# A change to a kernel

A Trainium2 kernel in raw Bass. Each change is traced through the code before it is run; then its result is given, and at the end why.

## The inputs

The reference program's inputs, by name, type and shape:

~~~text
L0_attn_hidden_states: float32 [16, 512, 128]
L0_attn_w_attn: float32 [384, 128]
L0_attn_b_attn: float32 [384]
L0_attn_w_proj: float32 [128, 128]
L0_attn_b_proj: float32 [128]
L0_ffn_Wg: float32 [128, 8]
L0_ffn_bg: float32 [8]
L0_ffn_W1: float32 [8, 128, 512]
L0_ffn_b1: float32 [8, 512]
L0_ffn_W2: float32 [8, 512, 128]
L0_ffn_b2: float32 [8, 128]
L1_attn_w_Q: float32 [128, 128]
L1_attn_w_K: float32 [128, 128]
L1_attn_w_V: float32 [128, 128]
L1_ffn_w_gate: float32 [352, 128]
L1_ffn_w_up: float32 [352, 128]
L1_ffn_w_down: float32 [128, 352]
~~~

## The kernel

This version passes the check below. Parts that the changes do not touch are left out, as marked.

~~~python
from contextlib import ExitStack
import concourse.bass as bass
from concourse import mybir
# ... lines 4 to 9 stand in the diff
ACT = mybir.ActivationFunctionType
X_AXIS = mybir.AxisListType.X
S = 512
TT = S // P
E = 128
H = 16
D = E // H
# ... lines 17 to 27 stand in the diff
QUADS = G * TT
UNITS = QUADS * HG
# ... lines 30 to 33 left out
        self.eng, self.number = eng, number
# ... lines 35 to 56 left out
def value(n):
    if not isinstance(n, Batch):
        return n
    scaled = n.loop.number if n.scale == 1 else n.loop.multiple(n.scale)
    if not n.offset:
        return scaled
    n.loop.eng.reg_add(n.loop.due, scaled, n.offset)
    return n.loop.due
def held(eng, n):
    if isinstance(n, Batch):
        eng.nop(nofuse=True)
def at(b):
    return b.loop.number + b.offset if isinstance(b, Batch) else b
# ... lines 70 to 75 stand in the diff
    def sb(self, name, shape, dt=F32):
        return self.ctx.enter_context(self.nc.sbuf_tensor(name, shape, dt))
    def sem(self, name):
        return self.ctx.enter_context(self.nc.semaphore(name))
def load_constants(nc, m, dram, NB):
    ctx = ExitStack()
# ... lines 82 to 98 stand in the diff
            nc.gpsimd.tensor_copy(m["expert_ids"][:, :], m["iota8"][:, :]).then_inc(set_, 1)
            for name in ("ident", "ident_bf"):
                nc.gpsimd.affine_select(out=m[name][:, :], in_=m[name][:, :], compare_op=ALU.not_equal, fill=1.0,
                                        base=0, pattern=[[-1, P]], channel_multiplier=1).then_inc(set_, 1)
# ... lines 103 to 126 stand in the diff
                sp.dma_start(m["x"][:, b, :].rearrange("p (t e) -> p t e", t=TT),
                             dram["x"][b].rearrange("(t p) e -> p t e", p=P)).then_inc(m["x_loaded"][min(b, 2)], 16)
# ... lines 129 to 144 left out
def attention(nc, m, psum, dram, NB, layer):
    causal = layer == 0
    wqk, wv = m[f"wqk{layer}"], m[f"wv{layer}"]
# ... lines 148 to 154 stand in the diff
        L = f"l{layer}_"
        sb = lambda name, shape, dt=F32: mem.sb(L + name, shape, dt)
        sem = lambda name: mem.sem(L + name)
        q_stack, k_stack, v_aug = m["q_stack"], m["k_stack"], m["v_aug"]
# ... lines 159 to 161 left out
        rstd = sb("rstd", [P, 4, TT])
# ... lines 163 to 173 stand in the diff
        if causal:
# ... lines 175 to 186 left out
        split_step = sem("split_step")
        parts_out = sem("parts_out")
        stacked = [sem(f"stacked{g}") for g in range(G)]
        s_mm = sem("s_mm")
        max_done = sem("max_done")
        rowmax_step = sem("rowmax_step")
        rowmaxT_mm = sem("rowmaxT_mm")
        rowmaxT_ready = sem("rowmaxT_ready")
        max_rows = sem("max_rows")
        st_mm = sem("st_mm")
        exp_done = sem("exp_done")
# ... lines 198 to 213 left out
        def bank_of(u):
            earlier = [v for v in range(u) if v % 3 == u % 3] or [v - UNITS for v in range(UNITS) if v % 3 == u % 3]
            return u % 3, earlier[-1] + 1
        first = lambda t: t * P if causal else 0
        keys = lambda t: (t + 1) * P if causal else S
        def misc_use(quad, i, runs):
            uses = {
                0: ("v", i + 1, 0), 1: ("max", i, 3), 2: ("out", i - 1, 3), 3: ("xnT", i + 2, 0),
                5: ("max", i + 1, 0), 6: ("out", i, 0), 7: ("qk", i + 2, 0), 8: ("qk", i + 2, 1),
                9: ("max", i + 1, 1), 10: ("out", i, 1), 13: ("max", i + 1, 2), 14: ("out", i, 2),
            }
            if causal:
                uses |= {11: ("attnT", i - 1, 0), 12: ("proj", i - 1, 0)}
            use = uses.get(quad)
            need = {0: runs["s"], 1: runs["e"], 2: runs["f"], 3: runs["p"], 5: runs["s"], 6: runs["e"],
                    7: runs["p"], 8: runs["p"], 9: runs["s"], 10: runs["e"], 11: runs["f"], 12: runs["f"],
                    13: runs["s"], 14: runs["e"]}
            return use if use and need[quad] else None
        def misc_read(use):
            kind, b, n = use
            return {"v": (v_ready, b + 1), "max": (rowmaxT_ready, b * G + n + 1), "out": (norm_step, (b * G + n + 1) * 2),
                    "xnT": (xnT_ready, b + 1), "qk": (qk_ready, b * 2 + n + 1), "attnT": (attnT_ready, b + 1),
                    "proj": (biased, b + 1)}[kind]
        def runs_of(i):
            return {"p": 0 <= i + 2 < NB, "s": 0 <= i + 1 < NB, "e": 0 <= i < NB, "f": 0 <= i - 1 < NB}
        def previous_use(quad, i, n):
            for back in range(1, 2 * QUADS):
                at, body = quad - back, i
                static = n
                if at < 0:
                    at, body, static = at + QUADS, i - 1, n - 1
                if at < 0 or static < -2:
                    return None
                if use := misc_use(at, body, runs_of(static)):
                    return use
            return None
# ... lines 250 to 256 left out
        def _(sp):
            def stack(b, n, g):
                sp.wait_ge(parts_out, value(32 * (b + 1)))
# ... lines 260 to 280 stand in the diff
                    stack(i + 1, n + 1, 3)
                if r["e"]:
                    max_out(i, n, 3)
                if r["s"]:
                    max_out(i + 1, n + 1, 0)
# ... lines 286 to 295 stand in the diff
                    stack(i + 2, n + 2, 1)
# ... lines 297 to 302 left out
        def _(pool):
# ... lines 304 to 324 left out
            def layernorm(b, n):
                pool.wait_ge(stats_done, value(2 * (b + 1)))
                held(pool, b)
                if n >= 1:
                    pool.wait_ge(xn_ready, value(b))
                    held(pool, b)
# ... lines 331 to 366 stand in the diff
                    split_max(i, n, 3)
# ... lines 368 to 388 left out
        @block.tensor
# ... lines 390 to 420 stand in the diff
# ... lines 421 to 429 left out
            def use_misc(use, n_use):
# ... lines 431 to 439 left out
                if kind == "v":
                    for t in range(TT):
                        last = nc.tensor.matmul(misc[:, t * P:(t + 1) * P], xnT[:, t * P:(t + 1) * P], wv[:, :],
# ... lines 443 to 453 stand in the diff
                        last = nc.tensor.transpose(misc[:, t * P:(t + 1) * P], oT[:, t * P:(t + 1) * P], ident[:, :])
# ... lines 455 to 466 left out
            def body(i, n):
# ... lines 468 to 489 stand in the diff
            def exp(b, n, quad, j):
                u = quad * HG + j
                c0 = first(quad % TT)
                act.wait_ge(st_mm, value(UNITS * b + u + 1))
                if n > 0 or quad >= 2:
                    act.wait_ge(pv_done, value(QUADS * b + quad - 1))
                nc.scalar.activation(probs[:, u % PSLOTS, c0:S], st_bank[bank_of(u)[0]][:, c0:S], ACT.Exp,
                                     scale=SCALE).then_inc(exp_done, 1)
            def read_misc(use, n_use):
                kind, b, k = use
                if kind == "xnT":
                    act.wait_ge(xnT_mm, value(b + 1))
                    if n_use >= 1:
                        act.wait_ge(v_mm, value(b))
                        act.wait_ge(qk_mm, value(2 * b))
                    nc.scalar.copy(xnT[:, :], misc[:, :]).then_inc(xnT_ready, 1)
# ... lines 506 to 512 stand in the diff
                    act.wait_ge(v_mm, b + 1)
                    if n_use >= 2:
                        act.wait_ge(pv_done, QUADS * (b - 1))
                    nc.scalar.copy(v_aug[n_use % 2][:, :, :, 0:D], misc[:, :].rearrange("p (t h d) -> p t h d", t=TT, h=H)
                                   ).then_inc(v_ready, 1)
# ... lines 518 to 526 stand in the diff
                        act.wait_ge(proj_mm, value(b))
                    nc.scalar.copy(attnT[:, :], misc[:, :]).then_inc(attnT_ready, 1)
            def take_out(b, n, g):
# ... lines 530 to 532 left out
                nc.scalar.copy(oT[:, :], pv_bank[:, :]).then_inc(oT_ready, 1)
            def body(i, n):
                r = runs_of(n)
# ... lines 536 to 547 stand in the diff
# ... lines 548 to 550 left out
        def _(dve):
# ... lines 552 to 557 left out
            def take_max(b, n, quad, j):
                g, t = divmod(quad, TT)
# ... lines 560 to 568 stand in the diff
                    nc.vector.tensor_tensor_reduce(scores, scores, m["mask_rows_q"][:, S - keys(t):S], 1.0, LOWEST,
                                                   ALU.add, ALU.max, rowmax[:, g % 2, c:c + 1]).then_inc(max_done, 1)
# ... lines 571 to 613 left out
            def body(i, n):
                r = runs_of(n)
                for quad in range(QUADS):
# ... lines 617 to 627 stand in the diff
# ... lines 628 to 633 left out
    base = LN_STEPS * b
# ... lines 635 to 655 left out
    last = nc.gpsimd.tensor_tensor(dst[:, :, :], dst[:, :, :], along_rows(r), ALU.mult)
# ... lines 657 to 663 left out
        last = nc.vector.bn_stats(stats[:, t, :], x[:, at(b), t * E:(t + 1) * E])
# ... lines 665 to 668 left out
        last = nc.vector.bn_aggr(mean_var[:, t, :], stats[:, t, :])
# ... lines 670 to 676 left out
        self.nc, self.step, self.rows, self.nblocks = nc, step, rows, nblocks
# ... lines 678 to 684 left out
    def largest(self, src, part=0, parts=1):
# ... lines 686 to 726 left out
TILE = 256
LANES = 4
# ... lines 729 to 737 left out
    ident = m["ident"]
# ... lines 739 to 746 left out
        mem = Mem(nc, ctx)
        sb = lambda name, shape, dt=F32: mem.sb("route_" + name, shape, dt)
# ... lines 749 to 761 left out
        in_step, before = sb("in_step", [P, NE]), sb("before", [P, NE], BF16)
# ... lines 763 to 767 left out
        earlier, ones = sb("earlier", [P, P], BF16), sb("ones", [P, P], BF16)
# ... lines 769 to 771 left out
        count, tiles, ends = sb("count", [P, NE]), sb("tiles", [P, NE]), sb("ends", [P, NE])
# ... lines 773 to 778 left out
        step, ratio_ready = sem("step"), sem("ratio_ready")
        rank_mm, slot_ready, scattered = sem("rank_mm"), sem("slot_ready"), [sem("scattered0"), sem("scattered1")]
        wT_mm, wT_ready, bias_mm, bias_added = sem("wT_mm"), sem("wT_ready"), sem("bias_mm"), sem("bias_added")
        count_mm, table, filled = sem("count_mm"), sem("table"), sem("filled")
# ... lines 783 to 1115 left out
def experts(nc, m, psum, dram, NB):
    ident = m["ident"]
    xT_bank, h_bank, y_bank = psum[0:2], psum[2:6], psum[6:8]
    NJ, SUB = expert_tiles(NB), TILE // P
    last_row = NE * routed_rows(NB) + (spare_tiles(NB) - 1) * TILE
    with ExitStack() as ctx:
        mem = Mem(nc, ctx)
        sb = lambda name, shape, dt=F32: mem.sb("experts_" + name, shape, dt)
        sem = lambda name: mem.sem("experts_" + name)
        rows = [sb(f"rows{k}", [P, SUB, E]) for k in range(LANES)]
# ... lines 1126 to 1246 left out
        self.at = {}
        count = {"s": 0, "t": 0}
# ... lines 1249 to 1268 left out
        for kind, k, offset in table:
# ... lines 1270 to 1273 left out
def layer_one(nc, m, psum, dram, NB, out):
    wqk, wv, x = m["wqk1"], m["wv1"], m["x"]
    ident, ident_bf = m["ident"], m["ident_bf"]
    s_banks, t_banks, pv_bank = psum[0:S_BANKS], psum[S_BANKS:S_BANKS + T_BANKS], psum[7]
    scratch = dram["scratch"]
# ... lines 1279 to 1302 left out
    at, due = uses.at, uses.due
    slots = range(FIRST, LAST)
    with ExitStack() as ctx:
        mem = Mem(nc, ctx)
        sb = lambda name, shape, dt=F32: mem.sb("l1_" + name, shape, dt)
        sem = lambda name: mem.sem("l1_" + name)
        q_stack, k_stack, v_aug = m["q_stack"], m["k_stack"], m["v_aug"]
        probs = sb("probs", [P, PSLOTS, S])
# ... lines 1311 to 1321 stand in the diff
        xn4, xq, xqT = sb("xn4", [P, TT * E]), sb("xq", [P, TT * E]), sb("xqT", [P, S])
# ... lines 1323 to 1325 left out
        s_mm, s_read, t_mm, t_read = sem("s_mm"), sem("s_read"), sem("t_mm"), sem("t_read")
        stats_done, ln_step, xn_ready = sem("stats_done"), sem("ln_step"), sem("xn_ready")
        split_step, parts_out = sem("split_step"), sem("parts_out")
        stacked = [sem(f"stacked{g}") for g in range(G)]
        rowmax_step, max_rows = sem("rowmax_step"), sem("max_rows")
# ... lines 1331 to 1343 left out
        def _(sp):
            def stack(b, g):
# ... lines 1346 to 1372 stand in the diff
                             result[:, b % 2, :].rearrange("p (t e) -> p t e", t=TT)).then_inc(stored[b % 2], 16)
# ... lines 1374 to 1386 left out
        def _(pool):
# ... lines 1388 to 1427 left out
            def normalise(b):
# ... lines 1429 to 1435 left out
# ... lines 1436 to 1467 stand in the diff
                                        ALU.add).then_inc(x_done, 1)
# ... lines 1469 to 1533 left out
        def _(pe):
# ... lines 1535 to 1539 left out
            def t_bank(key):
                p = at[key]
                if p >= T_BANKS:
                    pe.wait_ge(t_read, p - T_BANKS + 1)
                return t_banks[p % T_BANKS]
# ... lines 1545 to 1566 stand in the diff
                pe.wait_ge(t_read, at[("exp", a, HG - 1)] + 1)
                if quad == 0:
                    pe.wait_ge(t_read, at[("v", b, 0)] + 1)
# ... lines 1570 to 1585 left out
            def values(b):
                bank = t_bank(("v", b, 0))
                for t in range(TT):
                    last = nc.tensor.matmul(bank[:, t * P:(t + 1) * P], xnT[:, t * P:(t + 1) * P], wv[:, :],
# ... lines 1590 to 1599 stand in the diff
                for t in range(TT):
                    last = nc.tensor.transpose(bank[:, t * P:(t + 1) * P], oT[:, t * P:(t + 1) * P], ident[:, :])
# ... lines 1602 to 1626 left out
            def down(b, half):
# ... lines 1628 to 1635 left out
# ... lines 1636 to 1643 stand in the diff
# ... lines 1644 to 1649 left out
                            if kind == "xqT":
# ... lines 1651 to 1660 stand in the diff
# ... lines 1661 to 1669 left out
        def _(act):
# ... lines 1671 to 1673 left out
            def exp(a, j):
                bank = written(("exp", a, j))
                if a >= 2:
                    act.wait_ge(pv_done, a - 1)
                nc.scalar.activation(probs[:, (a * HG + j) % PSLOTS, :], bank[:, :], ACT.Exp, scale=SCALE).then_inc(t_read, 1)
            def read(kind, b, k):
                bank = written((kind, b, k))
                if kind == "xnT":
                    if b >= 1:
                        act.wait_ge(t_mm, at[("v", b - 1, 0)] + 1)
                        act.wait_ge(t_mm, at[("qk", b - 1, 1)] + 1)
# ... lines 1685 to 1691 stand in the diff
                        act.wait_ge(pv_done, QUADS * (b - 1))
                    nc.scalar.copy(v_aug[b % 2][:, :, :, 0:D], bank[:, :].rearrange("p (t h d) -> p t h d", t=TT, h=H)
# ... lines 1694 to 1701 stand in the diff
                    nc.scalar.copy(xqT[:, :], bank[:, :]).then_inc(t_read, 1)
# ... lines 1703 to 1750 left out
        def _(dve):
# ... lines 1752 to 1754 left out
            def take_max(a, j):
                b, quad = divmod(a, QUADS)
# ... lines 1757 to 1764 stand in the diff
# ... lines 1765 to 1842 left out
def build(nc, ins, out, NB):
    with ExitStack() as ctx:
        mem = Mem(nc, ctx)
        dram = dict(ins)
# ... lines 1847 to 1857 stand in the diff
            "bqk0": mem.sb("bqk0", [P, 2]), "bv0": mem.sb("bv0", [P, E]), "bp0": mem.sb("bp0", [P, E]),
            "wqk1": mem.sb("wqk1", [P, 2, E]), "wv1": mem.sb("wv1", [P, E]),
            "w_gate_e": mem.sb("w_gate_e", [P, 8]), "bg": mem.sb("bg", [P, 8]),
# ... lines 1861 to 1868 stand in the diff
        m["tile_row"], m["tile_expert"] = (mem.sb(n, [P, expert_tiles(NB) + LANES], I32) for n in ("tile_row", "tile_expert"))
# ... lines 1870 to 1882 left out
        layer_one(nc, m, psum, dram, NB, out)
# ... lines 1884 to 1890 stand in the diff
# ... lines 1891 to 1903 left out
def kernel(**inputs):
# ... lines 1905 to 1908 left out
    ins = {k: nc.dram_tensor(f"in_{k}", list(v.shape), mybir.dt.from_np(v.dtype), kind="ExternalInput").ap()
# ... lines 1910 to 1914 left out
~~~

## The check

Each version is built for the chip and then run in the instruction-level simulator with its race detector on. The run must end, and the outputs must be finite and agree with the reference within bounds. A version can fail by a data race, a semaphore race, a deadlock, NaN or inf, wrong values, a read of memory that it has not written, or a refusal by the build. The simulator fills memory that was never written with NaN and refuses most reads of bytes that still belong to an earlier tile.

## Change 1, to the kernel above

~~~diff
--- before.py
+++ after.py
@@ -4,6 +4,7 @@
 P = 128
 F32 = mybir.dt.float32
 BF16 = mybir.dt.bfloat16
+F32R = mybir.dt.float32r
 U32 = mybir.dt.uint32
 I32 = mybir.dt.int32
 ALU = mybir.AluOpType
@@ -17,11 +18,14 @@
 G = 4
 HG = H // G
 VW = 32
-PARTS = 3
-STACK = PARTS * PARTS * D
-MAXROW = 96
+PARTS = 2
+HALF = P // 2
+SLAB = PARTS * D
+ZEROROW = PARTS * SLAB
+MAXROW = ZEROROW + 1
+STACK_DMAS = 8
+MAX_DMAS = 2 * PARTS
 SCALE = float(D) ** -0.5
-MINUS_ONES = -(1.0 + 0xBF80 * 2.0 ** -23)
 MASKED = -1e30
 LOWEST = -3.4028234663852886e38
 EPS = 1e-5
@@ -70,6 +74,25 @@
 def over_batches(eng, first, end, body, by=2):
     for n in range(first, end):
         body(n, n)
+def stacked_rows(stack, j, g, end):
+    low = HALF * (j % 2)
+    return stack[low:low + end, 2 * g + j // 2, :].bitcast(F32R)
+def stack_parts(sp, stacks, scratch, g, stacked):
+    for which, stack in enumerate(stacks):
+        for half in range(2):
+            heads = (g * HG + 2 * half) * S
+            for i in range(PARTS):
+                low = HALF * half + i * SLAB
+                first, step = (i, 0) if which == 0 else (0, P * S)
+                src = bass.AP(scratch.tensor, (which * PARTS + first) * P * S + heads, [[step, PARTS], [H * S, D], [1, 2 * S]])
+                sp.dma_start(stack[low:low + SLAB, 2 * g:2 * g + 2, :].rearrange("p h t -> p (h t)"), src).then_inc(stacked, 16)
+def stack_max(sp, stack, rowmaxT, g, max_rows):
+    for half in range(2):
+        for i in range(PARTS):
+            row = HALF * half + MAXROW + i
+            src = (2 * i + half) * 2 * TT
+            sp.dma_start(stack[row:row + 1, 2 * g:2 * g + 2, :].rearrange("p h (t q) -> p (h t) q", q=P),
+                         rowmaxT[src:src + 2 * TT, :]).then_inc(max_rows, 16)
 class Mem:
     def __init__(self, nc, ctx):
         self.nc, self.ctx = nc, ctx
@@ -82,17 +105,16 @@
     with ctx:
         loaded = ctx.enter_context(nc.semaphore("weights_loaded"))
         set_ = ctx.enter_context(nc.semaphore("constants_set"))
-        q_cleared = ctx.enter_context(nc.semaphore("q_stacks_cleared"))
-        k_cleared = [ctx.enter_context(nc.semaphore(f"k_stack{i}_cleared")) for i in range(2)]
+        filled = ctx.enter_context(nc.semaphore("stacks_filled"))
         block = ctx.enter_context(nc.Block())
-        def zero(eng, stack, cleared):
-            eng.memset(stack[P // 2:P, :, :].rearrange("p h t -> p (h t)").bitcast(U32), 0).then_inc(cleared, 1)
+        def fill(eng, stack, constant):
+            eng.memset(stack[:, :, :].rearrange("p h t -> p (h t)"), constant).then_inc(filled, 1)
         @block.gpsimd
         def _(pool):
             nc.gpsimd.memset(m["ident"][:, :], 0.0).then_inc(set_, 1)
             nc.gpsimd.memset(m["ident_bf"][:, :], 0.0).then_inc(set_, 1)
             nc.gpsimd.memset(m["mask_rows_q"][:, :], 0.0).then_inc(set_, 1)
-            nc.gpsimd.memset(m["mask_rows_k"][:, :], 0.0).then_inc(set_, 1)
+            nc.gpsimd.memset(m["mask_rows_k"][:, :, :], 0.0).then_inc(set_, 1)
             nc.gpsimd.memset(m["minus_half"][:, :], -0.5).then_inc(set_, 1)
             nc.gpsimd.iota(m["iota8"][:, :], [[1, 8]], base=0, channel_multiplier=0).then_inc(set_, 1)
             pool.wait_ge(set_, 6)
@@ -103,24 +125,21 @@
             own = m["mask_rows_q"][:, S - P:S]
             nc.gpsimd.affine_select(out=own, in_=own, compare_op=ALU.is_ge,
                                     fill=MASKED, base=0, pattern=[[-1, P]], channel_multiplier=1).then_inc(set_, 1)
-            nc.gpsimd.affine_select(out=m["mask_rows_k"][:, :], in_=m["mask_rows_k"][:, :], compare_op=ALU.is_ge,
-                                    fill=MASKED, base=0, pattern=[[1, P]], channel_multiplier=-1).then_inc(set_, 1)
+            nc.gpsimd.affine_select(out=m["mask_rows_k"][:, :, :], in_=m["mask_rows_k"][:, :, :], compare_op=ALU.is_ge,
+                                    fill=MASKED, base=-HALF, pattern=[[HALF, 3], [-1, P]], channel_multiplier=1).then_inc(set_, 1)
             for i in range(2):
                 nc.gpsimd.memset(m["v_aug"][i][:, :, :, :], 0.0).then_inc(set_, 1)
             pool.wait_ge(set_, 13)
             for i in range(2):
                 nc.gpsimd.memset(m["v_aug"][i][:, :, :, D:D + 1], 1.0).then_inc(set_, 1)
             pool.wait_ge(set_, 15)
-            zero(nc.gpsimd, m["k_stack"][1], k_cleared[1])
-            for i in range(2):
-                zero(nc.gpsimd, m["q_stack"][i], q_cleared)
+            fill(nc.gpsimd, m["k_stack"][1], -1.0)
+            fill(nc.gpsimd, m["q_stack"][1], 0.0)
         @block.vector
         def _(dve):
-            zero(nc.vector, m["k_stack"][0], k_cleared[0])
-            for i in range(2):
-                dve.wait_ge(k_cleared[i], 1)
-                rows = m["k_stack"][i][MAXROW:MAXROW + PARTS, :, :].rearrange("p h t -> p (h t)").bitcast(F32)
-                nc.vector.memset(rows, MINUS_ONES).then_inc(k_cleared[i], 1)
+            fill(nc.vector, m["k_stack"][0], -1.0)
+            fill(nc.vector, m["q_stack"][0], 0.0)
+            nc.vector.memset(m["rowmax_parts"][:, :], 0.0).then_inc(filled, 1)
         @block.sync
         def _(sp):
             for b in range(NB):
@@ -148,7 +167,6 @@
     x = m["x"]
     ident, ident_bf = m["ident"], m["ident_bf"]
     s_bank, st_bank, pv_bank, misc = psum[0:3], psum[3:6], psum[6], psum[7]
-    misc_bf = misc[:, :].bitcast(BF16)
     scratch = dram["scratch"]
     with ExitStack() as ctx:
         mem = Mem(nc, ctx)
@@ -163,11 +181,10 @@
         xn = sb("xn", [P, TT, E])
         xnT = sb("xnT", [P, S])
         qk_f = [sb("q_f", [P, S]), sb("k_f", [P, S])]
-        qk_parts = [sb("q_parts", [P, PARTS, S], BF16), sb("k_parts", [P, PARTS, S], BF16)]
+        qk_parts = [sb("q_parts", [P, PARTS, S]), sb("k_parts", [P, PARTS, S])]
         rowmax = sb("rowmax", [P, 2, HG * TT])
-        rowmax_parts = sb("rowmax_parts", [P, PARTS, HG * TT], BF16)
-        rowmax_rest = sb("rowmax_rest", [P, HG * TT])
-        rowmaxT = sb("rowmaxT", [PARTS * HG * TT, P], BF16)
+        rowmax_parts = m["rowmax_parts"]
+        rowmaxT = sb("rowmaxT", [PARTS * HG * TT, P])
         oT = sb("oT", [P, S])
         recip = sb("recip", [P, TT * HG])
         attn = sb("attn", [P, 2, TT, E])
@@ -260,21 +277,10 @@
                 held(sp, b)
                 if n >= 2:
                     sp.wait_ge(st_mm, value(UNITS * (b - 2) + TT * HG * (g + 1)))
-                for which, tiles in enumerate((q_stack, k_stack)):
-                    for i in range(PARTS):
-                        rows = tiles[n % 2][i * PARTS * D:(i + 1) * PARTS * D, g * HG:(g + 1) * HG, :]
-                        base = which * PARTS * P * S + g * HG * S
-                        if which == 0:
-                            src = bass.AP(scratch.tensor, base + i * P * S, [[0, PARTS], [H * S, D], [1, HG * S]])
-                        else:
-                            src = bass.AP(scratch.tensor, base, [[P * S, PARTS], [H * S, D], [1, HG * S]])
-                        sp.dma_start(rows.rearrange("p h t -> p (h t)"), src).then_inc(stacked[g], 16)
+                stack_parts(sp, (q_stack[n % 2], k_stack[n % 2]), scratch, g, stacked[g])
             def max_out(b, n, g):
                 sp.wait_ge(rowmaxT_ready, value(b * G + g + 1))
-                for i in range(PARTS):
-                    dst = q_stack[n % 2][MAXROW + i:MAXROW + i + 1, g * HG:(g + 1) * HG, :]
-                    sp.dma_start(dst.rearrange("p h (t q) -> p (h t) q", q=P),
-                                 rowmaxT[i * HG * TT:(i + 1) * HG * TT, :]).then_inc(max_rows, 16)
+                stack_max(sp, q_stack[n % 2], rowmaxT, g, max_rows)
             def body(i, n):
                 r = runs_of(n)
                 if r["s"]:
@@ -286,10 +292,10 @@
                     max_out(i + 1, n + 1, 1)
                 if r["p"]:
                     for which in range(2):
-                        sp.wait_ge(split_step, value(8 * (i + 2) + 4 * (which + 1)))
+                        sp.wait_ge(split_step, value(4 * (i + 2) + 2 * (which + 1)))
                         held(sp, i)
                         if which == 0 and n + 2 >= 1:
-                            sp.wait_ge(stacked[G - 1], value(96 * (i + 2)))
+                            sp.wait_ge(stacked[G - 1], value(16 * STACK_DMAS * (i + 2)))
                         dst = bass.AP(scratch.tensor, which * PARTS * P * S, [[S, P], [P * S, PARTS], [1, S]])
                         sp.dma_start(dst, qk_parts[which][:, :, :]).then_inc(parts_out, 16)
                     stack(i + 2, n + 2, 0)
@@ -331,36 +337,22 @@
                 rows_normalised(nc, m, pool, b, n < 1, ln_step, mean_var, rstd, xn, x, (xnT_mm, b)).then_inc(xn_ready, 1)
             def split(b, n, which):
                 f, parts = qk_f[which], qk_parts[which]
-                base = 8 * b + 4 * which
                 pool.wait_ge(qk_ready, value(2 * b + which + 1))
                 if n >= 1 and which == 0:
                     pool.wait_ge(parts_out, value(32 * b))
-                held(pool, b)
-                nc.gpsimd.tensor_scalar(parts[:, 0, :], f[:, :], 1.0, 0.0, ALU.mult, ALU.add).then_inc(split_step, 1)
-                pool.wait_ge(split_step, value(base + 1))
-                nc.gpsimd.tensor_tensor(f[:, :], f[:, :], parts[:, 0, :], ALU.subtract).then_inc(split_step, 1)
-                pool.wait_ge(split_step, value(base + 2))
-                held(pool, b)
-                nc.gpsimd.tensor_scalar(parts[:, 1, :], f[:, :], 1.0, 0.0, ALU.mult, ALU.add).then_inc(split_step, 1)
-                pool.wait_ge(split_step, value(base + 3))
-                nc.gpsimd.tensor_tensor(parts[:, 2, :], f[:, :], parts[:, 1, :], ALU.subtract).then_inc(split_step, 1)
+                nc.gpsimd.tensor_copy(parts[:, 0, :].bitcast(F32R), f[:, :]).then_inc(split_step, 1)
+                pool.wait_ge(split_step, value(4 * b + 2 * which + 1))
+                nc.gpsimd.tensor_tensor(parts[:, 1, :], f[:, :], parts[:, 0, :], ALU.subtract).then_inc(split_step, 1)
             def split_max(b, n, g):
-                base = 4 * (b * G + g)
+                done = 2 * (b * G + g)
                 src = rowmax[:, g % 2, :]
-                parts, rest = rowmax_parts, rowmax_rest
+                high, low = (rowmax_parts[:, i * HG * TT:(i + 1) * HG * TT] for i in range(PARTS))
                 pool.wait_ge(max_done, value(UNITS * b + TT * HG * (g + 1)))
                 if n > 0 or g > 0:
                     pool.wait_ge(rowmaxT_mm, value(b * G + g))
-                    pool.wait_ge(rowmax_step, value(base))
-                held(pool, b)
-                nc.gpsimd.tensor_copy(parts[:, 0, :], src).then_inc(rowmax_step, 1)
-                pool.wait_ge(rowmax_step, value(base + 1))
-                nc.gpsimd.tensor_tensor(rest[:, :], src, parts[:, 0, :], ALU.subtract).then_inc(rowmax_step, 1)
-                pool.wait_ge(rowmax_step, value(base + 2))
-                held(pool, b)
-                nc.gpsimd.tensor_copy(parts[:, 1, :], rest[:, :]).then_inc(rowmax_step, 1)
-                pool.wait_ge(rowmax_step, value(base + 3))
-                nc.gpsimd.tensor_tensor(parts[:, 2, :], rest[:, :], parts[:, 1, :], ALU.subtract).then_inc(rowmax_step, 1)
+                nc.gpsimd.tensor_copy(high.bitcast(F32R), src).then_inc(rowmax_step, 1)
+                pool.wait_ge(rowmax_step, value(done + 1))
+                nc.gpsimd.tensor_tensor(low, src, high, ALU.subtract).then_inc(rowmax_step, 1)
             def body(i, n):
                 r = runs_of(n)
                 if r["e"]:
@@ -390,31 +382,34 @@
         def _(pe):
             def scores_for_max(b, n, g, t, j):
                 u = (g * TT + t) * HG + j
-                h = g * HG + j
                 k, taken = bank_of(u)
                 bank = s_bank[k]
                 if t == 0 and j == 0:
-                    pe.wait_ge(stacked[g], value(96 * (b + 1)))
+                    pe.wait_ge(stacked[g], value(16 * STACK_DMAS * (b + 1)))
                 if n > 0 or taken > 0:
                     pe.wait_ge(max_done, value(UNITS * b + taken))
                 t = TT - 1 - t
-                nc.tensor.matmul(bank[:, 0:keys(t)], q_stack[n % 2][0:MAXROW, h, t * P:(t + 1) * P],
-                                 k_stack[n % 2][0:MAXROW, h, 0:keys(t)], start=True, stop=True).then_inc(s_mm, 1)
-            def scores_for_exp(b, n, g, t, j):
-                u = (g * TT + t) * HG + j
-                h = g * HG + j
-                k, taken = bank_of(u)
-                bank = st_bank[k]
-                if t == 0 and j == 0:
-                    pe.wait_ge(max_rows, value(16 * PARTS * (b * G + g + 1)))
-                if n > 0 or taken > 0:
-                    pe.wait_ge(exp_done, value(UNITS * b + taken))
-                last = nc.tensor.matmul(bank[:, first(t):S], k_stack[n % 2][:, h, t * P:(t + 1) * P],
-                                        q_stack[n % 2][:, h, first(t):S], start=True, stop=not causal)
-                if causal:
-                    last = nc.tensor.matmul(bank[:, first(t):first(t) + P], ident_bf[:, :], m["mask_rows_k"][:, :],
-                                            start=False, stop=True)
-                last.then_inc(st_mm, 1)
+                q, k = (stacked_rows(stacks[n % 2], j, g, ZEROROW + 1) for stacks in (q_stack, k_stack))
+                nc.tensor.matmul(bank[:, 0:keys(t)], q[:, t * P:(t + 1) * P], k[:, 0:keys(t)], start=True, stop=True).then_inc(s_mm, 1)
+            def scores_for_exp(b, n, g, t, pair):
+                banks = []
+                for j in pair:
+                    bank, taken = bank_of((g * TT + t) * HG + j)
+                    banks.append(st_bank[bank])
+                    if t == 0 and j == 0:
+                        pe.wait_ge(max_rows, value(16 * MAX_DMAS * (b * G + g + 1)))
+                    if n > 0 or taken > 0:
+                        pe.wait_ge(exp_done, value(UNITS * b + taken))
+                    q, k = (stacked_rows(stacks[n % 2], j, g, MAXROW + PARTS) for stacks in (q_stack, k_stack))
+                    nc.tensor.matmul(banks[-1][:, first(t):S], k[:, t * P:(t + 1) * P], q[:, first(t):S], start=True, stop=False)
+                for queries in range(2):
+                    for j, bank in zip(pair, banks):
+                        rows = slice(HALF * (j % 2), HALF * (j % 2 + 1))
+                        c0 = first(t) + HALF * queries
+                        last = nc.tensor.matmul(bank[:, c0:c0 + HALF], m["mask_rows_k"][rows, 1 + queries - j % 2, :], ident_bf[rows, rows],
+                                                start=False, stop=queries == 1)
+                        if queries == 1:
+                            last.then_inc(st_mm, 1)
             def probs_v(b, n, quad):
                 g, t = divmod(quad, TT)
                 pe.wait_ge(exp_done, value(UNITS * b + (quad + 1) * HG))
@@ -443,11 +438,9 @@
                                                 start=True, stop=True)
                     last.then_inc(v_mm, 1)
                 if kind == "max":
-                    pe.wait_ge(rowmax_step, value(4 * (b * G + k + 1)))
+                    pe.wait_ge(rowmax_step, value(2 * (b * G + k + 1)))
                     held(pe, b)
-                    nc.tensor.transpose(misc_bf[0:PARTS * HG * TT, 0:P],
-                                        rowmax_parts[:, :, :].rearrange("p a n -> p (a n)"), ident_bf[:, :]
-                                        ).then_inc(rowmaxT_mm, 1)
+                    nc.tensor.transpose(misc[:, 0:P], rowmax_parts[:, :], ident[:, :]).then_inc(rowmaxT_mm, 1)
                 if kind == "out":
                     pe.wait_ge(oT_ready, value(b * G + k + 1))
                     for t in range(TT):
@@ -468,22 +461,22 @@
                 r = runs_of(n)
                 for quad in range(QUADS):
                     g, t = divmod(quad, TT)
-                    for j in range(HG):
-                        if j == HG // 2:
+                    for pair in ((0, 1), (2, 3)):
+                        if pair[0]:
                             if quad and r["e"]:
                                 probs_v(i, n, quad - 1)
                             if not quad and r["f"]:
                                 probs_v(i - 1, n - 1, QUADS - 1)
+                            if quad and (use := misc_use(quad - 1, i, r)):
+                                if before := previous_use(quad - 1, i, n):
+                                    read, count = misc_read(before)
+                                    pe.wait_ge(read, value(count))
+                                use_misc(use, misc_use(quad - 1, n, r)[1])
                         if r["e"]:
-                            scores_for_exp(i, n, g, t, j)
+                            scores_for_exp(i, n, g, t, pair)
                         if r["s"]:
-                            scores_for_max(i + 1, n + 1, g, t, j)
-                    use = misc_use(quad, i, r)
-                    if use:
-                        if before := previous_use(quad, i, n):
-                            read, count = misc_read(before)
-                            pe.wait_ge(read, value(count))
-                        use_misc(use, misc_use(quad, n, r)[1])
+                            for j in pair:
+                                scores_for_max(i + 1, n + 1, g, t, j)
             bodies(pe, body)
         @block.scalar
         def _(act):
@@ -506,7 +499,7 @@
                 if kind == "qk":
                     act.wait_ge(qk_mm, value(2 * b + k + 1))
                     if n_use >= 1:
-                        act.wait_ge(split_step, value(8 * b - 4 + 4 * k))
+                        act.wait_ge(split_step, value(4 * b - 2 + 2 * k))
                     bias = m["bqk0"][:, k:k + 1] if layer == 0 else 0.0
                     nc.scalar.activation(qk_f[k][:, :], misc[:, :], ACT.Identity, bias=bias).then_inc(qk_ready, 1)
                 if kind == "v" and layer == 1:
@@ -518,9 +511,9 @@
                 if kind == "max":
                     act.wait_ge(rowmaxT_mm, value(b * G + k + 1))
                     if n_use > 0 or k > 0:
-                        act.wait_ge(max_rows, value(16 * PARTS * (b * G + k)))
+                        act.wait_ge(max_rows, value(16 * MAX_DMAS * (b * G + k)))
                     rows = PARTS * HG * TT
-                    nc.scalar.copy(rowmaxT[:, :], misc_bf[0:rows, 0:P]).then_inc(rowmaxT_ready, 1)
+                    nc.scalar.copy(rowmaxT[:, :], misc[0:rows, 0:P]).then_inc(rowmaxT_ready, 1)
                 if kind == "attnT":
                     act.wait_ge(attnT_mm, value(b + 1))
                     if n_use >= 1:
@@ -536,12 +529,13 @@
                 for quad in range(QUADS):
                     if r["e"]:
                         exp(i, n, quad, 0)
+                        exp(i, n, quad, 1)
                     if quad:
                         if use := misc_use(quad - 1, i, r):
                             read_misc(use, misc_use(quad - 1, n, r)[1])
                     if r["e"]:
-                        for j in range(1, HG):
-                            exp(i, n, quad, j)
+                        exp(i, n, quad, 2)
+                        exp(i, n, quad, 3)
                     if quad % TT == 0 and quad and r["e"]:
                         take_out(i, n, quad // TT - 1)
                     if not quad and r["f"]:
@@ -560,9 +554,9 @@
                 u = quad * HG + j
                 dve.wait_ge(s_mm, value(UNITS * b + u + 1))
                 if t == 0 and j == 0 and (n > 0 or g >= 2):
-                    dve.wait_ge(rowmax_step, value(4 * (b * G + g - 1)))
+                    dve.wait_ge(rowmax_step, value(2 * (b * G + g - 1)))
                 t = TT - 1 - t
-                c = j * TT + t
+                c = (j % 2 * 2 + j // 2) * TT + t
                 scores = s_bank[bank_of(u)[0]][:, 0:keys(t)]
                 if causal:
                     held(dve, b)
@@ -617,11 +611,11 @@
                     if n + 3 < NB:
                         if quad == 14:
                             layernorm_stats(i + 3, n + 3)
-                    if r["s"]:
-                        for j in range(HG):
+                    for j in range(HG):
+                        if quad and j == HG // 2 and (use := misc_use(quad - 1, i, r)):
+                            read_misc(use, misc_use(quad - 1, n, r)[1])
+                        if r["s"]:
                             take_max(i + 1, n + 1, quad, j)
-                    if use := misc_use(quad, i, r):
-                        read_misc(use, misc_use(quad, n, r)[1])
             layernorm_stats(0, 0)
             bodies(dve, body)
 NE = 8
@@ -1311,11 +1305,10 @@
         stats, mean_var, rstd = sb("stats", [P, TT, 6]), sb("mean_var", [P, TT, 2]), sb("rstd", [P, 4, TT])
         xn, xnT = sb("xn", [P, TT, E]), sb("xnT", [P, S])
         qk_f = [sb("q_f", [P, S]), sb("k_f", [P, S])]
-        qk_parts = [sb("q_parts", [P, PARTS, S], BF16), sb("k_parts", [P, PARTS, S], BF16)]
+        qk_parts = [sb("q_parts", [P, PARTS, S]), sb("k_parts", [P, PARTS, S])]
         rowmax = sb("rowmax", [P, 2, HG * TT])
-        rowmax_parts = sb("rowmax_parts", [P, PARTS, HG * TT], BF16)
-        rowmax_rest = sb("rowmax_rest", [P, HG * TT])
-        rowmaxT = sb("rowmaxT", [PARTS * HG * TT, P], BF16)
+        rowmax_parts = m["rowmax_parts"]
+        rowmaxT = sb("rowmaxT", [PARTS * HG * TT, P])
         oT, recip, attn = sb("oT", [P, S]), sb("recip", [P, TT * HG]), sb("attn", [P, 2, TT, E])
         slot_now, chosen_rows = sb("slot_now", [P, TT * 2], I32), sb("chosen_rows", [P, TT * 2, E])
         stats4, mean_var4, rstd4 = sb("stats4", [P, TT, 6]), sb("mean_var4", [P, TT, 2]), sb("rstd4", [P, 4, TT])
@@ -1346,27 +1339,16 @@
                 sp.wait_ge(parts_out, 32 * (b + 1))
                 if b >= 2:
                     sp.wait_ge(t_mm, group_end("exp", b - 2, g))
-                for which, tiles in enumerate((q_stack, k_stack)):
-                    for i in range(PARTS):
-                        rows = tiles[b % 2][i * PARTS * D:(i + 1) * PARTS * D, g * HG:(g + 1) * HG, :]
-                        base = which * PARTS * P * S + g * HG * S
-                        if which == 0:
-                            src = bass.AP(scratch.tensor, base + i * P * S, [[0, PARTS], [H * S, D], [1, HG * S]])
-                        else:
-                            src = bass.AP(scratch.tensor, base, [[P * S, PARTS], [H * S, D], [1, HG * S]])
-                        sp.dma_start(rows.rearrange("p h t -> p (h t)"), src).then_inc(stacked[g], 16)
+                stack_parts(sp, (q_stack[b % 2], k_stack[b % 2]), scratch, g, stacked[g])
             def parts(b, which):
-                sp.wait_ge(split_step, 8 * b + 4 * (which + 1))
+                sp.wait_ge(split_step, 4 * b + 2 * (which + 1))
                 if which == 0 and b >= 1:
-                    sp.wait_ge(stacked[G - 1], 96 * b)
+                    sp.wait_ge(stacked[G - 1], 16 * STACK_DMAS * b)
                 dst = bass.AP(scratch.tensor, which * PARTS * P * S, [[S, P], [P * S, PARTS], [1, S]])
                 sp.dma_start(dst, qk_parts[which][:, :, :]).then_inc(parts_out, 16)
             def max_out(b, g):
                 sp.wait_ge(t_read, at[("rowmax", b, g)] + 1)
-                for i in range(PARTS):
-                    dst = q_stack[b % 2][MAXROW + i:MAXROW + i + 1, g * HG:(g + 1) * HG, :]
-                    sp.dma_start(dst.rearrange("p h (t q) -> p (h t) q", q=P),
-                                 rowmaxT[i * HG * TT:(i + 1) * HG * TT, :]).then_inc(max_rows, 16)
+                stack_max(sp, q_stack[b % 2], rowmaxT, g, max_rows)
             def store(b):
                 sp.wait_ge(added, b + 1)
                 sp.dma_start(out[b].rearrange("(t p) e -> p t e", p=P),
@@ -1436,32 +1418,23 @@
                 nc.gpsimd.tensor_tensor(xn[:, :, :], xn[:, :, :], along_rows(rstd[:, 1, :]), ALU.mult).then_inc(xn_ready, 1)
             def split(b, which):
                 f, parts = qk_f[which], qk_parts[which]
-                base = 8 * b + 4 * which
                 pool.wait_ge(t_read, at[("qk", b, which)] + 1)
                 if b >= 1:
                     pool.wait_ge(parts_out, 32 * b)
-                nc.gpsimd.tensor_scalar(parts[:, 0, :], f[:, :], 1.0, 0.0, ALU.mult, ALU.add).then_inc(split_step, 1)
-                pool.wait_ge(split_step, base + 1)
-                nc.gpsimd.tensor_tensor(f[:, :], f[:, :], parts[:, 0, :], ALU.subtract).then_inc(split_step, 1)
-                pool.wait_ge(split_step, base + 2)
-                nc.gpsimd.tensor_scalar(parts[:, 1, :], f[:, :], 1.0, 0.0, ALU.mult, ALU.add).then_inc(split_step, 1)
-                pool.wait_ge(split_step, base + 3)
-                nc.gpsimd.tensor_tensor(parts[:, 2, :], f[:, :], parts[:, 1, :], ALU.subtract).then_inc(split_step, 1)
+                nc.gpsimd.tensor_copy(parts[:, 0, :].bitcast(F32R), f[:, :]).then_inc(split_step, 1)
+                pool.wait_ge(split_step, 4 * b + 2 * which + 1)
+                nc.gpsimd.tensor_tensor(parts[:, 1, :], f[:, :], parts[:, 0, :], ALU.subtract).then_inc(split_step, 1)
             def split_max(b, g):
                 n = b * G + g
-                src, parts, rest = rowmax[:, g % 2, :], rowmax_parts, rowmax_rest
+                src = rowmax[:, g % 2, :]
+                high, low = (rowmax_parts[:, i * HG * TT:(i + 1) * HG * TT] for i in range(PARTS))
                 pool.wait_ge(s_read, group_end("max", b, g))
                 if n >= 1:
                     before = divmod(n - 1, G)
                     pool.wait_ge(t_mm, at[("rowmax", *before)] + 1)
-                    pool.wait_ge(rowmax_step, 4 * n)
-                nc.gpsimd.tensor_copy(parts[:, 0, :], src).then_inc(rowmax_step, 1)
-                pool.wait_ge(rowmax_step, 4 * n + 1)
-                nc.gpsimd.tensor_tensor(rest[:, :], src, parts[:, 0, :], ALU.subtract).then_inc(rowmax_step, 1)
-                pool.wait_ge(rowmax_step, 4 * n + 2)
-                nc.gpsimd.tensor_copy(parts[:, 1, :], rest[:, :]).then_inc(rowmax_step, 1)
-                pool.wait_ge(rowmax_step, 4 * n + 3)
-                nc.gpsimd.tensor_tensor(parts[:, 2, :], rest[:, :], parts[:, 1, :], ALU.subtract).then_inc(rowmax_step, 1)
+                nc.gpsimd.tensor_copy(high.bitcast(F32R), src).then_inc(rowmax_step, 1)
+                pool.wait_ge(rowmax_step, 2 * n + 1)
+                nc.gpsimd.tensor_tensor(low, src, high, ALU.subtract).then_inc(rowmax_step, 1)
             def add_x(b):
                 pool.wait_ge(s_read, at[("out", b, G - 1)] + 1)
                 nc.gpsimd.tensor_tensor(x[:, b, :], x[:, b, :], attn[:, b % 2, :, :].rearrange("p t e -> p (t e)"),
@@ -1545,22 +1518,20 @@
             def scores_for_max(a, j):
                 b, quad = divmod(a, QUADS)
                 g, t = divmod(quad, TT)
-                h_ = g * HG + j
                 if t == 0 and j == 0:
-                    pe.wait_ge(stacked[g], 96 * (b + 1))
+                    pe.wait_ge(stacked[g], 16 * STACK_DMAS * (b + 1))
                 bank = s_bank(("max", a, j))
                 t = TT - 1 - t
-                nc.tensor.matmul(bank[:, :], q_stack[b % 2][0:MAXROW, h_, t * P:(t + 1) * P],
-                                 k_stack[b % 2][0:MAXROW, h_, :], start=True, stop=True).then_inc(s_mm, 1)
+                q, k = (stacked_rows(stacks[b % 2], j, g, ZEROROW + 1) for stacks in (q_stack, k_stack))
+                nc.tensor.matmul(bank[:, :], q[:, t * P:(t + 1) * P], k, start=True, stop=True).then_inc(s_mm, 1)
             def scores_for_exp(a, j):
                 b, quad = divmod(a, QUADS)
                 g, t = divmod(quad, TT)
-                h_ = g * HG + j
                 if t == 0 and j == 0:
-                    pe.wait_ge(max_rows, 16 * PARTS * (b * G + g + 1))
+                    pe.wait_ge(max_rows, 16 * MAX_DMAS * (b * G + g + 1))
                 bank = t_bank(("exp", a, j))
-                nc.tensor.matmul(bank[:, :], k_stack[b % 2][:, h_, t * P:(t + 1) * P],
-                                 q_stack[b % 2][:, h_, :], start=True, stop=True).then_inc(t_mm, 1)
+                q, k = (stacked_rows(stacks[b % 2], j, g, MAXROW + PARTS) for stacks in (q_stack, k_stack))
+                nc.tensor.matmul(bank[:, :], k[:, t * P:(t + 1) * P], q, start=True, stop=True).then_inc(t_mm, 1)
             def probs_v(a):
                 b, quad = divmod(a, QUADS)
                 g, t = divmod(quad, TT)
@@ -1590,10 +1561,9 @@
                                             start=True, stop=True)
                 last.then_inc(t_mm, 1)
             def turned_max(b, g):
-                pe.wait_ge(rowmax_step, 4 * (b * G + g + 1))
-                bank = t_bank(("rowmax", b, g))[:, :].bitcast(BF16)
-                nc.tensor.transpose(bank[0:PARTS * HG * TT, 0:P], rowmax_parts[:, :, :].rearrange("p a n -> p (a n)"),
-                                    ident_bf[:, :]).then_inc(t_mm, 1)
+                pe.wait_ge(rowmax_step, 2 * (b * G + g + 1))
+                bank = t_bank(("rowmax", b, g))
+                nc.tensor.transpose(bank[:, 0:P], rowmax_parts[:, :], ident[:, :]).then_inc(t_mm, 1)
             def turned_out(b, g):
                 pe.wait_ge(oT_ready, b * G + g + 1)
                 bank = s_bank(("out", b, g))
@@ -1636,8 +1606,8 @@
                 last.then_inc(t_mm, 1)
             for s in slots:
                 e, a = uses.exp_quad(s), uses.max_quad(s)
-                for j in range(HG):
-                    if j == HG // 2:
+                for pair in ((0, 1), (2, 3)):
+                    if pair[0]:
                         if uses.exp_quad(s - 1) is not None:
                             probs_v(uses.exp_quad(s - 1))
                         for kind, b, k in due(MIDDLE, s):
@@ -1651,10 +1621,12 @@
                                 turned_xq(b)
                             if kind == "turn":
                                 turned_hq(b, k)
-                    if e is not None:
-                        scores_for_exp(e, j)
-                    if a is not None:
-                        scores_for_max(a, j)
+                    for j in pair:
+                        if e is not None:
+                            scores_for_exp(e, j)
+                    for j in pair:
+                        if a is not None:
+                            scores_for_max(a, j)
                 for kind, b, k in due(END, s):
                     if kind == "qk":
                         project(b, k)
@@ -1685,7 +1657,7 @@
                     nc.scalar.copy(xnT[:, :], bank[:, :]).then_inc(t_read, 1)
                 if kind == "qk":
                     if b >= 1:
-                        act.wait_ge(split_step, 8 * b - 4 + 4 * k)
+                        act.wait_ge(split_step, 4 * b - 2 + 2 * k)
                     nc.scalar.activation(qk_f[k][:, :], bank[:, :], ACT.Identity, bias=0.0).then_inc(t_read, 1)
                 if kind == "v":
                     if b >= 2:
@@ -1694,8 +1666,8 @@
                                    ).then_inc(t_read, 1)
                 if kind == "rowmax":
                     if b > 0 or k > 0:
-                        act.wait_ge(max_rows, 16 * PARTS * (b * G + k))
-                    nc.scalar.copy(rowmaxT[:, :], bank[:, :].bitcast(BF16)[0:PARTS * HG * TT, 0:P]).then_inc(t_read, 1)
+                        act.wait_ge(max_rows, 16 * MAX_DMAS * (b * G + k))
+                    nc.scalar.copy(rowmaxT[:, :], bank[0:PARTS * HG * TT, 0:P]).then_inc(t_read, 1)
                 if kind == "xqT":
                     if b >= 1:
                         act.wait_ge(s_mm, at[("up", b - 1, TT - 1)] + 1)
@@ -1757,8 +1729,8 @@
                 g, t = divmod(quad, TT)
                 bank = written(("max", a, j))
                 if t == 0 and j == 0 and b * G + g >= 2:
-                    dve.wait_ge(rowmax_step, 4 * (b * G + g - 1))
-                c = j * TT + TT - 1 - t
+                    dve.wait_ge(rowmax_step, 2 * (b * G + g - 1))
+                c = (j % 2 * 2 + j // 2) * TT + TT - 1 - t
                 nc.vector.tensor_reduce(rowmax[:, g % 2, c:c + 1], bank[:, :], X_AXIS, ALU.max).then_inc(s_read, 1)
             def read(kind, b, k):
                 bank = written((kind, b, k))
@@ -1847,11 +1819,11 @@
         dram["rows_in"] = nc.dram_tensor("rows_in", [NE * routed_rows(NB) + spare_tiles(NB) * TILE, E], F32, kind="Internal").ap()
         dram["rows_out"] = nc.dram_tensor("rows_out", [expert_tiles(NB), TILE, E], F32, kind="Internal").ap()
         dram["b1_by_expert"] = dram["b1"].rearrange("p (e c) -> p e c", e=NE)
-        dram["scratch"] = nc.dram_tensor("scratch", [2, PARTS, P, S], BF16, kind="Internal").ap()
+        dram["scratch"] = nc.dram_tensor("scratch", [2, PARTS, P, S], F32, kind="Internal").ap()
         m = {
             "x": mem.sb("x_res", [P, NB, S]),
             "ident": mem.sb("ident", [P, P]), "ident_bf": mem.sb("ident_bf", [P, P], BF16),
-            "mask_rows_q": mem.sb("mask_rows_q", [P, S], BF16), "mask_rows_k": mem.sb("mask_rows_k", [P, P], BF16),
+            "mask_rows_q": mem.sb("mask_rows_q", [P, S], BF16), "mask_rows_k": mem.sb("mask_rows_k", [P, 3, P], BF16),
             "minus_half": mem.sb("minus_half", [P, 8]),
             "iota8": mem.sb("iota8", [P, 8], I32), "expert_ids": mem.sb("expert_ids", [P, 8]),
             "wqk0": mem.sb("wqk0", [P, 2, E]), "wv0": mem.sb("wv0", [P, E]), "wp0": mem.sb("wp0", [P, E]),
@@ -1861,8 +1833,9 @@
             "b2": mem.sb("b2", [8, E]),
             "w_in_T": mem.sb("w_in_T", [P, 2, HID]), "w_down_T": mem.sb("w_down_T", [P, len(CHUNKS), E]),
         }
-        m["q_stack"] = [mem.sb(f"q_stack{i}", [P, H, S], BF16) for i in range(2)]
-        m["k_stack"] = [mem.sb(f"k_stack{i}", [P, H, S], BF16) for i in range(2)]
+        m["rowmax_parts"] = mem.sb("rowmax_parts", [P, P])
+        m["q_stack"] = [mem.sb(f"q_stack{i}", [P, H // 2, S]) for i in range(2)]
+        m["k_stack"] = [mem.sb(f"k_stack{i}", [P, H // 2, S]) for i in range(2)]
         m["v_aug"] = [mem.sb(f"v_aug{i}", [P, TT, H, VW]) for i in range(2)]
         m["slots"] = mem.sb("slots", [P, NB // STEP, ST * 2], I32)
         m["shares"] = mem.sb("shares", [P, NB // STEP, ST * 2])
@@ -1884,7 +1857,7 @@
 def laid_out(inputs):
     import numpy as np
     a = {k: np.asarray(v) for k, v in inputs.items()}
-    heads_last = lambda w: w.reshape(w.shape[0], H, D).transpose(0, 2, 1).reshape(w.shape[0], E)
+    heads_last = lambda w: w.reshape(w.shape[0], G, 2, 2, D).transpose(0, 4, 1, 3, 2).reshape(w.shape[0], E)
     w_attn, b_attn = a["L0_attn_w_attn"], a["L0_attn_b_attn"]
     wq, wk, wv = (w_attn[i * E:(i + 1) * E].T for i in range(3))
     bq, bk, bv = (b_attn[i * E:(i + 1) * E].reshape(1, E) for i in range(3))
~~~

### Trace

1. Hunks in order.
 - Constants: PARTS=2, HALF=64, SLAB=16, ZEROROW=32, MAXROW=33, 8 stack DMAs and 4 max DMAs per group.
 - Helpers `stacked_rows`, `stack_parts`, `stack_max`.
 - Constants block: float32 fills of the stacks and `rowmax_parts`, `filled`, a three-plane `mask_rows_k`.
 - `attention`: `misc_bf` gone, float32 `qk_parts` and `rowmaxT`, SP calls the helpers, the Pool splits take two steps, PE works on pairs, and misc uses move to the middle of the next quad on PE, ACT and DVE.
 - DVE: max column permuted.
 - `layer_one`: the same changes.
 - `build`: scratch F32, stacks `[P, 8, S]`, `rowmax_parts` shared. `laid_out`: new head order.

2. Head layout. `reshape(.., G, 2, 2, D).transpose(0, 4, 1, 3, 2)` puts head 4g+2a+c, dim d, at row 16d+4g+2c+a. `stack_parts` starts at head row 4g+2*half and takes `[1, 2 * S]`, so half=c and the two slots are a=0,1. `stacked_rows` reads half j%2, slot 2g+j//2. For g=1, j=3: c=1, a=1, scratch row 16d+7, partitions 64 up, slot 3. These agree. The bias passes through the same reshape.

3. Stack contents. For q, i=0 and step 0 puts part 0 in both eight-row groups; i=1 does so with part 1. For k, parts 0 and 1 appear in each slab. Rows 0..31 and 64..95 therefore hold all four products. Eight DMAs give 128 per batch, matching `16 * STACK_DMAS`. Each destination `[16, 1024]` has as many elements as its source 2x8x1024.

4. Unwritten rows? The max matmul reads rows 0..32 and the exp matmul rows 0..34, in each half. The fills cover all partitions: k is -1, q is 0. Row 32 contributes 0 times -1. Rows 33 and 34 (97 and 98) of q come from `stack_max`, with k still -1 there, which subtracts both parts. All four tiles are filled once: stack 0 of each by Vector, stack 1 by Pool. No printed line waits on `filled`; the fills sit in their own Block, and its end lies in unseen or library code, as for the other constants.

5. Row maximum. DVE writes c=(j%2*2+j//2)*4+t. After the transpose, row 16i+c holds part i. `stack_max` reads from (2i+half)*8, eight rows, which are (a,t) in order. For i=1, half=1, rows 24..31 go to partition 98. This agrees, and 64 increments per group match `16 * MAX_DMAS`. The transpose reads 128 columns; 32 are written by Pool and the other 96 are zeroed by Vector's memset. Input, identity and output are fp32.

6. Does dropping `rowmax_step >= base` expose `high`? Pool waits for `rowmaxT_mm >= n`. PE issued that transpose only after `rowmax_step >= 2n`, so the previous subtract had completed. DVE's reuse of a rowmax half waits for 2(bG+g-1), which is the end of group g-2. For g=2, b=0 that is 2, the completion of group 0.

7. The q/k split. Batch 0: which=0 gives 1,2 and which=1 gives 3,4. SP waits for 2 and 4. Pool's subtract waits for 4b+2*which+1. ACT before batch b waits for 4b-2 and 4b, the last reader of each f. `parts_out >= 32b` guards both tiles. `f` is no longer rewritten.

8. Mask. The select keeps a value where -64+p+64m-key >= 0. The matmul takes p=64c+q and m=1+queries-c, giving q+64*queries-key >= 0, so keys not after the query are kept. m runs over 0,1,2. For c=1, queries=0: m=0, value q-key. For c=0, queries=1: m=2, value q+64-key. `ident_bf[rows, rows]` is a 64x64 identity. The mask is now unconditional; the printed `layer_one` handles layer 1 itself.

9. Do different row tiles meet in one bank? The Trainium skill's PSUM page says two TensorE writes from different row tiles of one tiling mode into one bank and quadrant collide unless software synchronizes them. Units u and u+1 use banks u%3 and (u+1)%3, so they differ. Each mask matmul uses the same half as its score matmul. Unit u+3 in the same bank uses the other half, but waits for `exp_done` (or `max_done`) covering u. Only one accumulation group per bank is open, and `start=True` covers all columns that the masks add to. In `layer_one` adjacent uses take different banks behind `t_read` or `s_read`. That hazard closes.

10. Can pairs deadlock? At quad q, PE wants the exp of (q-1, 2) before unit (q,1), then (q-1, 3) and (q, 0) before the second pair. ACT issues exp 0 and 1 before its misc read, and exp (q,0) needs the `st_mm` of its own unit, from PE's first pair, and probs_v(q-2), both issued earlier. PE's misc(q-1) follows probs_v(q-1); ACT and DVE read it between units 1 and 2. The last use, 14, is done at quad 15; neither 15 nor 4 has a use, so none is lost. PE, ACT and DVE agree.

11. Can scratch be overwritten while group 2 is being read? SP first passes `max_out(i+1, n+1, 1)`. Its misc use is now PE quad 10, after scores_for_max at quad 8 waited on `stacked[2]`. `stacked[3]` is awaited explicitly. The max rows also do not overlap the max matmul: it stops at row 32, while the DMA writes 33 and 34. Refilling for b+2 waits for the group's final `st_mm`. ACT waits for 64n on `max_rows` before reusing `rowmaxT`, so groups do not mix in that semaphore.

12. Operands. Both score operands are float32r and start at partition 0 or 64, legal row positions. Outputs are fp32 with at most 512 columns. DMAs keep float32. The low part is stored as plain float32, reaching the matmul by DMA; the Trainium skill does not say whether a float32r operand needs a rounded producer. Its rounding error is a second-order remainder, so values should hold.

13. Space. Stacks are equal at 16 KiB each. `qk_parts` adds 2048 bytes, `rowmaxT` 256, the mask 512, shared `rowmax_parts` 512 less the old 96, and `rowmax_rest` drops 64. Growth is about 3.1 KiB; the total cannot be formed.

14. No printed line gives a race, deadlock or bad value. The riskiest new access is the pair of half-array matmuls, closed by distinct banks plus the `exp_done` and `max_done` waits. What remains is a build refusal over float32r producers or space. The forecast is a pass.

Verdict before the run: it passes the check (chance of passing: 73 in 100).

### Result

The version passed the check. It also gave the right result on a Trainium2 chip.

## Why change 1 passed

A near version failed with a data race:

~~~text
RaceCondition: Serialization hazard (Pool instruction with Q7 core 4 reading SBUF partitions 64-79 then Pool instruction with Q7 core 0 reading SBUF partitions 64-79): the earlier instruction is Pool instruction #15 and engine Pool is only synchronized with Pool instructions through #11 when the current instruction issues; two Q7 cores both reading, or both writing, the same 16 SBUF partitions at the same time can corrupt data and hang the Pool engine (seen on trn2 hardware). Make the Pool engine wait for the earlier instruction's completion before it issues the current one.
Earlier instruction:
[cut]
~~~

From that version to this one:

~~~diff
--- before.py
+++ after.py
@@ -126,14 +126,12 @@
             nc.gpsimd.affine_select(out=own, in_=own, compare_op=ALU.is_ge,
                                     fill=MASKED, base=0, pattern=[[-1, P]], channel_multiplier=1).then_inc(set_, 1)
-            for low in (0, HALF):
-                rows = m["mask_rows_k"][low:low + HALF, :, :]
-                nc.gpsimd.affine_select(out=rows, in_=rows, compare_op=ALU.is_ge, fill=MASKED,
-                                        base=0, pattern=[[HALF, 2], [-1, P]], channel_multiplier=1).then_inc(set_, 1)
+            nc.gpsimd.affine_select(out=m["mask_rows_k"][:, :, :], in_=m["mask_rows_k"][:, :, :], compare_op=ALU.is_ge,
+                                    fill=MASKED, base=-HALF, pattern=[[HALF, 3], [-1, P]], channel_multiplier=1).then_inc(set_, 1)
             for i in range(2):
                 nc.gpsimd.memset(m["v_aug"][i][:, :, :, :], 0.0).then_inc(set_, 1)
-            pool.wait_ge(set_, 14)
+            pool.wait_ge(set_, 13)
             for i in range(2):
                 nc.gpsimd.memset(m["v_aug"][i][:, :, :, D:D + 1], 1.0).then_inc(set_, 1)
-            pool.wait_ge(set_, 16)
+            pool.wait_ge(set_, 15)
             fill(nc.gpsimd, m["k_stack"][1], -1.0)
             fill(nc.gpsimd, m["q_stack"][1], 0.0)
@@ -409,5 +407,5 @@
                         rows = slice(HALF * (j % 2), HALF * (j % 2 + 1))
                         c0 = first(t) + HALF * queries
-                        last = nc.tensor.matmul(bank[:, c0:c0 + HALF], m["mask_rows_k"][rows, queries, :], ident_bf[rows, rows],
+                        last = nc.tensor.matmul(bank[:, c0:c0 + HALF], m["mask_rows_k"][rows, 1 + queries - j % 2, :], ident_bf[rows, rows],
                                                 start=False, stop=queries == 1)
                         if queries == 1:
@@ -1826,5 +1824,5 @@
             "x": mem.sb("x_res", [P, NB, S]),
             "ident": mem.sb("ident", [P, P]), "ident_bf": mem.sb("ident_bf", [P, P], BF16),
-            "mask_rows_q": mem.sb("mask_rows_q", [P, S], BF16), "mask_rows_k": mem.sb("mask_rows_k", [P, 2, P], BF16),
+            "mask_rows_q": mem.sb("mask_rows_q", [P, S], BF16), "mask_rows_k": mem.sb("mask_rows_k", [P, 3, P], BF16),
             "minus_half": mem.sb("minus_half", [P, 8]),
             "iota8": mem.sb("iota8", [P, 8], I32), "expert_ids": mem.sb("expert_ids", [P, 8]),
~~~

The easiest place to break was the `mask_rows_k` setup on Pool. The matmuls need mask rows on partitions 0..63 and on 64..127, each with a 64-row query offset. The near version built them with two `affine_select` calls on `rows = m["mask_rows_k"][low:low + HALF, :, :]`. By the settled core map, cores count from the operand's start partition, so in the `low = 64` call core 0 reads 64-79. In an operand starting at 0 over 128 partitions, core 4 reads them. The message reports that pair. Its earlier instruction is cut; likely it is the full-height select on `own`, because the `low = 0` call covers only 64 partitions and has no core 4. Pool was synchronized only through #11, short of #15.

The passing line selects `m["mask_rows_k"][:, :, :]` with `base=-HALF, pattern=[[HALF, 3], [-1, P]]`. It starts at 0, so core 4 keeps 64-79 in both selects. Three planes replace the second start: with p = 64c+q and plane `1 + queries - j % 2`, where c is `j % 2`, the value is q + 64*queries - key, so both halves read the right causal mask. One select fewer makes the waits 13 and 15, matching 6+1+2+1+1+2 and two more. The rule comes from the message and the settled core map.

The trace in hindsight. One statement is too broad: step 9 says that units u and u+1 always use different banks. With `UNITS` = 64, unit 63 of a batch and unit 0 of the next both use bank 0, with different halves, and only the `exp_done` or `max_done` wait separates them, since `bank_of(0)` gives taken = 0 and the wait is for `UNITS * b`. The conclusion of step 9 still holds. Step 8 proved the three planes' values. But no step asked which Q7 core touches which partitions in neighbouring Pool instructions, so the forecast did not close the hazard the near version hit. The recount of `set_` to 13 was also missing. Step 4 left the order after the fills to unseen or library code, and step 13 could not form a space total. The build's acceptance settles the space and float32r operand doubts for this version; the check and the chip run settle the values of the unrounded low part for the inputs tested.

To carry over. When a Pool instruction's operand is changed to start at a partition other than 0, map its cores from that start and check that Pool waits for completion between it and any Pool instruction, earlier or later, in which another core also reads, or also writes, the same 16 partitions. Adding planes in the free dimension can avoid the shifted start, if the plane index and wait counts are rechecked.
